# A change to a kernel

A Trainium2 kernel in raw Bass. Each change is traced through the code before it is run; then its result is given, and at the end why.

## The inputs

From the reference program:

~~~python
kernel_name = 'mk_macaron_d1_jaxref_r8_122c66'
~~~

The reference program's inputs, by name, type and shape:

~~~text
L0_attn_x: float32 [4, 512, 512]
L0_attn_Wq: float32 [512, 4096]
L0_attn_Wk: float32 [512, 1024]
L0_attn_Wv: float32 [512, 1024]
L0_attn_Wo: float32 [4096, 512]
L0_attn_bo: float32 [512]
L0_ffn_Wq: float32 [64, 512]
L0_ffn_Wr: float32 [48, 64]
L0_ffn_aux_keys: float32 [128, 64]
L0_ffn_aux_values: float32 [128, 512]
L0_ffn_Wvd: float32 [32, 512]
L0_ffn_Wvu: float32 [512, 32]
L0_ffn_Wu1: float32 [128, 512]
L0_ffn_bu1: float32 [128]
L0_ffn_Wu2: float32 [1, 128]
L0_ffn_bu2: float32 [1]
L0_ffn_gate_w1: float32 []
L0_ffn_gate_bias: float32 []
L0_ffn_log_rel: float32 [128]
~~~

## The kernel

This version passes the check below. Parts that the changes do not touch are left out, as marked.

~~~python
from contextlib import ExitStack
import concourse.bass as bass
from concourse import mybir
ALU = mybir.AluOpType
ACT = mybir.ActivationFunctionType
F32 = mybir.dt.float32
BF16 = mybir.dt.bfloat16
F16 = mybir.dt.float16
AX_X = mybir.AxisListType.X
P = 128
B, T, C = 4, 512, 512
NT = B * T // P
TB = T // P
CC = C // P
G, HG, D = 8, 4, 128
# ... lines 16 to 22 left out
NROPE = 4
# ... lines 24 to 29 left out
NB = 20
TURNS = [(0, 13), (13, 20)]
def high(i, j):
    return i + 3 * j
def low(i, j):
    return 7 + 3 * i + j
NU = B * G
NS = NU * HG
PIECES = ["K", "Q0", "Q1", "V", "Q2", "Q3"]
KINDS = PIECES + ["W0", "W1", "W2", "W3"]
NRAW = 8
PE_A = {6: [("QRY", 0, 0)], 7: [("SCR", 0, 0)], 9: [("SCR", 0, 1)], 10: [("HID", 0, 0)], 12: [("HOUT", 0, 0), ("ET", 0, 0)],
        18: [("AUX", 0, 0), ("AUX", 0, 1)], 20: [("AUX", 0, 2), ("AUX", 0, 3)]}
PE_B = {15: [("QRY", 1, 0)], 16: [("SCR", 1, 0)], 22: [("SCR", 1, 1)], 28: [("HID", 1, 0)], 30: [("ET", 1, 0), ("HOUT", 1, 0)]}
DVE_A = {0: [("nrm", 0, 0)], 1: [("nrm", 0, 1)], 2: [("nrm", 0, 2)],
         3: [("nrm", 0, 3)], 6: [("qlo", 0, 0)], 7: [("scr", 0, 0)], 8: [("top", 0, 0)], 9: [("scr", 0, 1)],
         10: [("top", 0, 1)], 12: [("hout", 0, 0), ("g1", 0, 0), ("et", 0, 0)],
         14: [("g2", 0, 0)], 16: [("g3", 0, 0)],
         18: [("aux", 0, 0), ("mom", 1, 0), ("aux", 0, 1), ("mom", 1, 1)],
         20: [("aux", 0, 2), ("mom", 1, 2), ("aux", 0, 3), ("mom", 1, 3), ("var", 1, 0)],
         22: [("std", 1, 0), ("nrm", 1, 0)], 23: [("nrm", 1, 1)], 24: [("nrm", 1, 2)], 25: [("nrm", 1, 3)]}
DVE_B = {6: [("var", 2, 0)], 8: [("std", 2, 0), ("nrm", 2, 0)], 9: [("nrm", 2, 1)],
         10: [("nrm", 2, 2)], 11: [("nrm", 2, 3)],
         15: [("qlo", 1, 0)], 16: [("scr", 1, 0)], 17: [("top", 1, 0)], 22: [("scr", 1, 1)], 23: [("top", 1, 1)],
         30: [("et", 1, 0), ("hout", 1, 0)]}
ACT_A = {0: [("hi", 0, 0)], 1: [("hi", 0, 1)], 2: [("hi", 0, 2)], 3: [("hi", 0, 3)], 4: [("xup", 0, 0), ("xup", 0, 1)],
         5: [("xup", 0, 2), ("xup", 0, 3)], 6: [("qhi", 0, 0)], 10: [("gelu", 0, 0)], 11: [("exp", 0, 0)], 12: [("et", 0, 0)],
         13: [("gexp", 0, 0)], 15: [("gexp", 0, 1)], 21: [("root", 1, 0)], 22: [("hi", 1, 0)], 23: [("hi", 1, 1)],
         24: [("hi", 1, 2)], 25: [("hi", 1, 3)]}
ACT_B = {7: [("root", 2, 0)], 8: [("hi", 2, 0)], 9: [("hi", 2, 1)], 10: [("hi", 2, 2)], 11: [("hi", 2, 3)],
         13: [("xup", 2, 0), ("xup", 2, 1)], 15: [("qhi", 1, 0), ("xup", 2, 2), ("xup", 2, 3)], 25: [("exp", 1, 0)],
         28: [("gelu", 1, 0)], 30: [("et", 1, 0)]}
POOL_A = {0: [("lo", 0, 0)], 1: [("lo", 0, 1)], 2: [("lo", 0, 2)], 3: [("lo", 0, 3)],
          22: [("lo", 1, 0)], 23: [("lo", 1, 1)], 24: [("lo", 1, 2)], 25: [("lo", 1, 3)],
          26: [("bob", 1, 0), ("bob", 1, 1)], 27: [("bob", 1, 2), ("bob", 1, 3)]}
POOL_B = {8: [("lo", 2, 0)], 9: [("lo", 2, 1)], 10: [("lo", 2, 2)], 11: [("lo", 2, 3)]}
# ... lines 66 to 72 stand in the diff
    if b >= 1:
        out += [(name, k, b - 1, i) for name, k, i in table_b.get(u, [])]
    if b + 1 < B:
        out += [(name, k, b + 1, i) for name, k, i in table_a.get(u, [])]
    return out
def queries_of(n, h):
    q = (n, h + 2) if h < 2 else (n + 1, h - 2)
    return [("Q",) + q + (0,)] if q[0] < NU else []
def rest_of(n, h):
    r = {0: [("O", n - 2, 2, 0)], 1: [("K", n + 1, 0, 0), ("O", n - 2, 3, 0)], 2: [("O", n - 1, 0, 0)],
         3: [("V", n + 1, 0, 0), ("O", n - 1, 1, 0)]}[h]
    return [t for t in r if 0 <= t[1] < NU]
HEAD = ([("LT", 0, 0, i) for i in range(4)] + [("QRY", 0, 0, 0), ("SCR", 0, 0, 0), ("SCR", 0, 0, 1), ("HID", 0, 0, 0), ("HOUT", 0, 0, 0),
        ("ET", 0, 0, 0), ("MEAN", 0, 0, 0)] + [("AUX", 0, 0, i) for i in range(4)] + [("LT", 1, 0, i) for i in range(4)])
FIRST = [("V", 0, 0, 0), ("K", 0, 0, 0), ("Q", 0, 0, 0), ("Q", 0, 1, 0)]
LAST = [("O", NU - 2, 2, 0), ("O", NU - 2, 3, 0)] + [("O", NU - 1, i, 0) for i in range(4)]
APART = (1, B - 1, 3)
TAIL = ([(("AUX", 1, 0, i), 4 + i) for i in range(4)] + [(("LT", 2, 3, i), i) for i in range(4)]
# ... lines 91 to 102 stand in the diff
        n, h = divmod(s, HG)
        out = out + queries_of(n, h) + side(PE_A, PE_B, s) + rest_of(n, h)
    return out + LAST
RING = ring()
BANK = {t: i % 4 for i, t in enumerate(RING)}
BEFORE = {t: RING[i - 4] if i >= 4 else None for i, t in enumerate(RING)}
holds = {BANK[t]: t for t in RING[-4:]}
for t_, k_ in TAIL:
    BANK[t_] = k_
    BEFORE[t_] = holds.get(k_, ("ATT", NS - 1, 0, 0))
    holds[k_] = t_
PREPARED = {"pe": ["rk", "rmat", "wqT", "u1T", "v2"], "act": ["rk", "wq sums", "wq rows", "wq", "b0", "b1", "wu1", "v2"],
            "dve": ["wq scales", "wq", "b0", "b1", "u1T", "v2"]}
def prepared(engine, what):
    return PREPARED[engine].index(what) + 1
REFILL = {0: [(1, "Q1"), (-1, "W3")], 1: [(1, "Q2"), (1, "V")], 2: [(1, "Q3"), (2, "K"), (0, "W0")],
          3: [(2, "Q0"), (0, "W1"), (0, "W2")]}
HEAD_ITEMS = ([(0, k) for k in ("K", "Q0", "V", "Q1", "Q2", "Q3", "W0", "W1", "W2", "W3")]
              + [(1, k) for k in PIECES])
STAGED = [(1, k) for k in PIECES]
FROM_STAGING = [(1, k) for k in PIECES[:4]]
def refills(s):
    n, h = divmod(s, HG)
    out = []
    if s == NS - 1:
        out = [(NU - 1, "W3")]
    return out + [(n + d, kind) for d, kind in REFILL[h] if 0 <= n + d < NU and (n + d, kind) not in FROM_STAGING]
def made(s):
    return [it for it in refills(s) if it[0] < G and it not in HEAD_ITEMS]
ITEMS = list(HEAD_ITEMS)
MADE_AT = [-1] * len(ITEMS)
for s_ in range(NS):
    for it_ in made(s_):
        ITEMS.append(it_)
        MADE_AT.append(s_)
ITEM = {it: r for r, it in enumerate(ITEMS)}
# ... lines 139 to 141 left out
def macaron_kernel(nc: bass.Bass, x, wqkv, wo, bo, cosq, sinq, cosk, sink,
# ... lines 143 to 145 left out
    with ctx:
# ... lines 147 to 150 left out
        def sem(name):
            return ctx.enter_context(nc.semaphore(name))
        X = sb("X", [P, NT, C], F32)
# ... lines 154 to 158 left out
        wosp = sb("wosp", [P, 2, HG, 2, C], F16)
        kTh, kTl = sb("kTh", [P, 2, T], BF16), sb("kTl", [P, 2, T], F16)
        vh, vl = sb("vh", [P, 2, TB, D], BF16), sb("vl", [P, 2, TB, D], F16)
        qTh, qTl = sb("qTh", [P, HG, T], BF16), sb("qTl", [P, HG, T], F16)
        t1, t2 = sb("t1", [P, NROPE, T], F32), sb("t2", [P, NROPE, T], F32)
# ... lines 164 to 167 left out
        oTf = sb("oTf", [P, HG * T], F32)
        oTh = oTf[:, :].bitcast(BF16).rearrange("p (m h t) -> p m h t", m=2, h=HG)
        oTl = sb("oTl", [P, 2, HG, T], F16)
# ... lines 171 to 205 left out
        gT = sb("gT", [P, T], F32)
        lv, nv = sb("lv", [P, 2, NT], F32), sb("nv", [P, 2, NT], F32)
        lsum, lmean = sb("lsum", [P, 2], F32), sb("lmean", [P, 2], F32)
        gl, gv = sb("gl", [P, 2, NT], F32), sb("gv", [P, 2, NT], F32)
        gt, gt2, gt3 = (sb(n, [P, NT], F32) for n in ("gt", "gt2", "gt3"))
        rsc = sb("rsc", [P, TB, NSLOT], F32)
        mr = sb("mr", [P, TB, NSLOT], F32)
        asc = sb("asc", [P, 2, TB, NSLOT], F32)
        m8 = sb("m8", [P, TB, 8], F32)
        mnr, sm, gs = sb("mnr", [P, 2, NT], F32), sb("sm", [P, 2, NT], F32), sb("gs", [P, 2, NT], F32)
        e0h, e0l = sb("e0h", [P, T], BF16), sb("e0l", [P, T], F16)
        rawf = raw[:, :, :].rearrange("p r n -> p (r n)")
        XF = rawf[:, 0:2 * C * CC // 2].bitcast(F16).rearrange("p (m t) -> p m t", m=2 * CC)
        e1h = rawf[:, 2048:3072].bitcast(BF16).rearrange("p (b t) -> p b t", b=B)
        e1l = rawf[:, 3072:4096].bitcast(F16).rearrange("p (b t) -> p b t", b=B)
        PJ = pb("PJ", [P, 4, T], F32)
        SC = pb("SC", [P, 3, T], F32)
        PV = pb("PV", [P, T], F32)
        SCf = SC[:, :, :].rearrange("p b n -> p (b n)")
        ld_x = {n: sem(f"ld_x{n}") for n in (0, 2, 4, 8, 12)}
        ld_fr, ld_fq, ld_fu, ld_fv, ld_fs = sem("ld_fr"), sem("ld_fq"), sem("ld_fu"), sem("ld_fv"), sem("ld_fs")
        ld_t, st_out = sem("ld_t"), sem("st_out")
        ln_x = {where: sem(f"ln_x{where}") for where in ("hl", 0, 1)}
        ld_r = [sem(f"ld_r{k}") for k in range(NRAW)]
        ld_s = {k: sem(f"ld_s{k}") for k in KINDS}
        st_w = {k: sem(f"st_w{k}") for k in KINDS}
        cst0, cst = sem("cst0"), sem("cst")
        dch = sem("dch")
        fs_pe, fs_act, fs_dve, fu_lo = sem("fs_pe"), sem("fs_act"), sem("fs_dve"), sem("fu_lo")
        a_tot = sem("a_tot")
        ln_m, ln_v, ln_sd, ln_h, ln_t, ln_hi, ln_lo = (
            [sem(f"{n}{k}") for k in range(3)] for n in ("ln_m", "ln_v", "ln_sd", "ln_h", "ln_t", "ln_hi", "ln_lo"))
        x_ab, x_up = ({k: sem(f"{n}{k}") for k in (0, 2)} for n in ("x_ab", "x_up"))
        bo_add, ln_log = sem("bo_add"), sem("ln_log")
        (q_ps, q_hi, q_lo, u_ps, u_g, u_l, u_d, g_lv, g_ln, g_sum, g_ps, g_mean, r_sc, r_use, r_mn, r_e, r_t, r_hi, r_lo,
         r_aux, r_gs, r_xd) = (
# ... lines 242 to 248 stand in the diff
        rope_mul, rope_sum = sem("rope_mul"), sem("rope_sum")
        rope_hi, rope_lo = sem("rope_hi"), sem("rope_lo")
        v_hi, v_lo = sem("v_hi"), sem("v_lo")
        s_sc, d_min, a_exp = sem("s_sc"), sem("d_min"), sem("a_exp")
        d_rec, a_norm = sem("d_rec"), sem("a_norm")
        a_ph, d_pl = sem("a_ph"), sem("d_pl")
        p_turned = [[sem(f"p_turned{m}{r}") for r in range(2)] for m in range(2)]
        s_pv, o_hi, o_lo = sem("s_pv"), sem("o_hi"), sem("o_lo")
        o_add = sem("o_add")
        x_v = x.rearrange("(n p) c -> p n c", p=P)
        out_v = out.rearrange("(n p) c -> p n c", p=P)
        def bank(task):
            k = BANK[task]
            if k < 4:
                return PJ[:, k, :]
            return SC[:, k - 4, :] if k < 7 else PV[:, :]
        def score_bank(f, bb, i):
            if f == 0 and bb == 0 and i % 2:
                return SC[:, 1 + i // 2, 0:2 * NSLOT]
            if (f, bb, i) == APART:
                return bank(("SCT", f, bb, i))[:, 0:2 * NSLOT]
            return bank(("SCR", f, bb, i // 2))[:, 2 * NSLOT * (i % 2):2 * NSLOT * (i % 2 + 1)]
        def apart(f, bb):
            return (f, bb) in ((0, 0), (1, B - 1))
        def query_bank(f, bb, j):
            if j and apart(f, bb):
                return PV[:, 0:2 * P] if f == 0 else bank(("QRT", f, bb, 1))[:, 0:2 * P]
            if apart(f, bb):
                return bank(("QRY", f, bb, 0))[:, 0:2 * P]
            return bank(("QRY", f, bb, 0))
        def query_columns(f, bb, j):
            return slice(2 * P * j, 2 * P * (j + 1)) if apart(f, bb) else slice(0, T)
        def query_tiles(f, bb, j):
            return 4 * bb + (2 * j + 2 if apart(f, bb) else 4)
        QUERIES = [(0, 0), (0, 1), (0, 2), (1, 0), (0, 3), (1, 1), (1, 2), (1, 3)]
        def rope_index(kind, n, idx):
            return 5 * n if kind == "K" else 5 * n + idx + 1
        def taken(n):
            return (r_xa[1], BY_ACT.index(n) + 1) if n in BY_ACT else (r_xd[1], BY_DVE.index(n) + 1)
# ... lines 288 to 317 left out
        def weight_slot(kind, n):
            if kind[0] == "W":
                return wosp[:, n % 2, int(kind[1]), :, :]
            return wsp[:, PIECES.index(kind), :, :]
        def made_slot(kind, n):
            if (n, kind) not in STAGED:
                return weight_slot(kind, n)
            k = PIECES.index(kind)
# ... lines 326 to 328 left out
        def loads_before(kind, n):
            e = 1 if (1, kind) in STAGED and (1, kind) not in FROM_STAGING else 0
            return 0 if n == 1 else n - G + e
        def kept_at(kind, n):
            return kept[n % G, KINDS.index(kind), :, :, :]
        def raw_source(kind, n):
            if kind[0] == "W":
                return wo[n % G, :, int(kind[1]), :]
            return wqkv[n % G, :, PIECES.index(kind), :, :].rearrange("p c d -> p (c d)")
# ... lines 338 to 366 left out
        def landed(k, bb, i):
            where = staging(k, i)
            return ln_x[where], 16 * (turns[where].index((k, bb, i)) + 1)
# ... lines 370 to 377 left out
        def _(sp):
            def raw_load(r):
                n, kind = ITEMS[r]
                if r >= NRAW:
                    sp.wait_ge(w_lo, r - NRAW + 1)
                sp.dma_start(raw[:, r % NRAW, :], raw_source(kind, n)).then_inc(ld_r[r % NRAW], 16)
            def load_x(n, k):
                sp.dma_start(X[:, n:n + k, :], x_v[:, n:n + k, :]).then_inc(ld_x[n], 16)
            for dst, src in ((fwrT[:, :], f_wrT), (fkeyT[:, :], f_keyT), (fwr[:, :], f_wr)):
                sp.dma_start(dst, src).then_inc(ld_fr, 16)
            sp.dma_start(fwq, f_wq).then_inc(ld_fq, 16)
            sp.dma_start(fwu1T, f_wu1T.rearrange("(c p) n -> p c n", p=P)).then_inc(ld_fu, 16)
            load_x(4, 4)
            for dst, src in ((fvalT, f_valT.rearrange("(c p) n -> p c n", p=P)),
                             (fwvdT[:, :, :], f_wvdT.rearrange("(c p) n -> p c n", p=P)), (fwvuT, f_wvuT)):
                sp.dma_start(dst, src).then_inc(ld_fv, 16)
# ... lines 394 to 397 left out
            def keep(r):
                n, kind = ITEMS[r]
                sp.wait_ge(w_lo, r + 1)
                sp.dma_start(kept_at(kind, n), made_slot(kind, n)).then_inc(st_w[kind], 16)
            def load_kept(n, kind):
                sem_, val = weight_used(kind, n)
                sp.wait_ge(sem_, val)
                if n < G + 2:
                    sp.wait_ge(st_w[kind], 32 if n == 1 else 16 * G)
                if loads_before(kind, n):
                    sp.wait_ge(ld_s[kind], 16 * loads_before(kind, n))
                sp.dma_start(weight_slot(kind, n), kept_at(kind, n)).then_inc(ld_s[kind], 16)
            def turn(s, r):
                par = s % 2
                k0, k1 = TURNS[r]
                sp.wait_ge(a_ph, 4 * s + 4)
                sp.wait_ge(d_pl, 4 * s + 2 * r + 2)
                sp.dma_start_transpose(pT[:, par, k0:k1, :], phl[:, par, k0:k1, :].rearrange("p k t -> p (k t)")
                                       ).then_inc(p_turned[par][r], 16)
            def turn_normal(k, bb, i):
                both = XF if k == 2 else XT[:, bb % 2, :, :]
                if i == 0:
                    if k == 0 and bb >= 2:
                        sp.wait_ge(s_q, 4 * G * (bb - 1))
                    if k == 1:
                        sp.wait_ge(u_ps[0], bb + 1)
                        sp.wait_ge(q_ps[0], 4 * bb + 4)
                    if k == 2:
                        sp.wait_ge(w_lo, len(ITEMS))
                        if bb:
                            sp.wait_ge(u_ps[1], bb)
                            sp.wait_ge(q_ps[1], 4 * bb)
                sp.wait_ge(ln_lo[k], 4 * bb + i + 1)
                sp.dma_start_transpose(both[:, :, lo_slice(i)], halves_of(k, i)).then_inc(ln_x[staging(k, i)], 16)
            raw_load(2)
            raw_load(3)
            for r in range(4, NRAW):
                raw_load(r)
            for dst, src in ((ck[:, :], cosk), (sk[:, :], sink), (cq[:, :], cosq), (sq[:, :], sinq),
                             (bob[:, :], bo.to_broadcast([P, C]))):
                sp.dma_start(dst, src).then_inc(ld_t, 16)
            for r in range(NHEAD):
                keep(r)
                raw_load(r + NRAW)
            for s in range(NS):
                for n, kind in refills(s):
                    if n >= G or (n, kind) in STAGED:
                        load_kept(n, kind)
                for r in range(NHEAD, len(ITEMS)):
                    if KEEP_AT[r] == s:
                        keep(r)
                for r in range(NHEAD + NRAW, len(ITEMS)):
                    if RAW_AT[r] == s:
                        raw_load(r)
                if s:
                    turn(s - 1, 0)
# ... lines 454 to 470 stand in the diff
            nc.gpsimd.memset(maskw[:, :], 0.0)
            nc.gpsimd.memset(eps[:, :], EPS)
            nc.gpsimd.memset(ones[:, :], 1.0).then_inc(cst0, 1)
            pool.wait_ge(cst0, 1)
            nc.gpsimd.affine_select(out=ident[:, :], in_=ident[:, :], compare_op=ALU.not_equal, fill=1.0,
                                    base=0, pattern=[[-1, P]], channel_multiplier=1)
            nc.gpsimd.affine_select(out=maskw[:, T - P:T], in_=maskw[:, T - P:T], compare_op=ALU.is_ge, fill=MASKED,
                                    base=0, pattern=[[-1, P]], channel_multiplier=1).then_inc(cst, 1)
            def parts(k):
                return [slice(i * T // k, (i + 1) * T // k) for i in range(k)]
            def add_bias(bb, i):
                if bb == 0 and i == 0:
                    pool.wait_ge(ld_t, 80)
                pool.wait_ge(ln_h[1], 4 * bb + 4)
                n = 4 * bb + i
                for c in parts(1):
                    ins = nc.gpsimd.tensor_tensor(X[:, n, c], X[:, n, c], bob[:, c], ALU.add)
                ins.then_inc(bo_add, 1)
            def normal_lo(k, bb, i):
                both = halves_of(k, i)
                pool.wait_ge(ln_hi[k], 4 * bb + i + 1)
                hi, lo, x_ = both[:, 0:C], both[:, C:2 * C], normal_of(k, bb, i)
                for c in parts(1):
                    ins = nc.gpsimd.tensor_tensor(lo[:, c], x_[:, c], hi[:, c], ALU.subtract)
                ins.then_inc(ln_lo[k], 1)
            def weight_low(r):
                n, kind = ITEMS[r]
                w = made_slot(kind, n)
                if r < NSPLIT:
                    pool.wait_ge(ld_r[r], 16)
                    nc.gpsimd.tensor_copy(w[:, 0, :].bitcast(BF16), raw[:, r, :]).then_inc(w_own, 1)
                    pool.wait_ge(w_own, r + 1)
                else:
                    pool.wait_ge(w_hi, r - NSPLIT + 1)
                for c in parts(1):
                    ins = nc.gpsimd.tensor_tensor(w[:, 1, c], raw[:, r % NRAW, c], w[:, 0, c].bitcast(BF16), ALU.subtract)
                ins.then_inc(w_lo, 1)
            def rope(kind, n, idx):
# ... lines 509 to 511 left out
                for c in parts(1):
                    ins = nc.gpsimd.tensor_tensor(t1[:, j, c], t1[:, j, c], t2[:, j, c], ALU.add)
# ... lines 514 to 516 left out
                for c in parts(1):
                    ins = nc.gpsimd.tensor_tensor(lo[:, c], t1[:, j, c], hi[:, c], ALU.subtract)
                ins.then_inc(rope_lo, 1)
            def out_lo(s):
                n, h = divmod(s, HG)
# ... lines 522 to 539 left out
            pool.wait_ge(r_mn[0], 2)
            for n in range(4):
                nc.gpsimd.tensor_scalar(X[:, n, :], X[:, n, :], xa[:, 0, n:n + 1], xb[:, 0, n:n + 1], ALU.mult,
                                        ALU.add).then_inc(x_up[0], 1)
            pool.wait_ge(r_mn[0], 4)
            for r in range(NSPLIT):
                weight_low(r)
            pool.wait_ge(r_gs[0], 1)
            for r in range(NSPLIT, 6):
                weight_low(r)
            pool.wait_ge(ln_h[1], 4)
            for r in range(6, BYDVE[0]):
                weight_low(r)
            pool.wait_ge(w_lo, BYDVE[-1] + 1)
            weight_low(BYDVE[-1] + 1)
            pool.wait_ge(rope_lo, 2)
            weight_low(BYDVE[-1] + 2)
            rope("Q", 0, 1)
            for r in range(BYDVE[-1] + 3, NHEAD):
                weight_low(r)
            for s in range(NS):
                n, h = divmod(s, HG)
                if s >= 2:
                    out_lo(s - 2)
                for _, m, idx, _ in queries_of(n, h):
                    rope("Q", m, idx)
                for stage, k, bb, i in side(POOL_A, POOL_B, s):
                    if stage == "bob":
                        add_bias(bb, i)
                    if stage == "lo":
                        normal_lo(k, bb, i)
                for kind, m, _, _ in rest_of(n, h):
                    if kind == "K":
                        rope("K", m, 0)
                if s < TB:
                    add_bias(0, s)
                for it in made(s):
# ... lines 577 to 586 stand in the diff
            for n in (0, 2):
                act.dma_start(X[:, n:n + 2, :], x_v[:, n:n + 2, :]).then_inc(ld_x[n], 16)
            for dst, src in ((lrb[:, :], f_lr.to_broadcast([P, NSLOT])), (bu1[:, :], f_bu1), (wu2T[:, :], f_wu2T),
                             (bu2[:, :], f_bu2.to_broadcast([P, 1])), (gw[:, :], f_gw.to_broadcast([P, 1])),
                             (gb[:, :], f_gb.to_broadcast([P, 1]))):
                act.dma_start(dst, src).then_inc(ld_fs, 16)
            LOGS = "natural_log_exp_and_others"
            def root(k, call, c0, c1):
                c = slice(c0, c1)
                act.wait_ge(ln_v[k], 3 if k == 0 and call else call + 1)
                nc.scalar.activation(lvar[:, k, c], mv[:, k, c, 1], ACT.Ln, bias=eps[:, 0:1]).then_inc(ln_log, 1)
                roots[0] += 1
                act.wait_ge(ln_log, roots[0])
                nc.scalar.activation(rstd[:, k, c], lvar[:, k, c], ACT.Exp, scale=-0.5).then_inc(ln_sd[k], 1)
            def turned_hi(k, bb, i):
                hi, _ = xt_of(k, bb)
                act.wait_ge(ln_t[k], i + 1)
                if k == 1 and i == 0:
                    act.wait_ge(u_ps[0], 1)
                    act.wait_ge(q_ps[0], 4)
                if k == 2 and i == 0:
                    act.wait_ge(u_ps[1], bb)
                    act.wait_ge(q_ps[1], 4 * bb)
                nc.scalar.copy(hi[:, :, lo_slice(i)], bank(("LT", k, bb, i)).rearrange("p (c t) -> p c t", c=CC)
                               ).then_inc(ln_hi[k], 1)
            def normal_hi(k, bb, i):
                f = 0 if k < 2 else 1
                act.wait_ge(ln_h[k], 4 * bb + i + 1)
                if i == 0:
                    used = bb + 1 if k == 1 else bb
                    if used:
                        act.wait_ge(r_t[f], 4 * used)
                where = staging(k, i)
                j = turns[where].index((k, bb, i))
                if j:
                    act.wait_ge(ln_x[where], 16 * j)
                nc.scalar.copy(halves_of(k, i)[:, 0:C], normal_of(k, bb, i)).then_inc(ln_hi[k], 1)
            def base(k, bb, i):
# ... lines 625 to 627 left out
                nc.scalar.activation(X[:, n, :], X[:, n, :], ACT.Identity, bias=xb[:, k, n:n + 1],
                                     scale=xa[:, k, n:n + 1]).then_inc(x_up[k], 1)
            def query_hi(f, bb, j=0):
                act.wait_ge(q_ps[f], query_tiles(f, bb, j))
                k = QUERIES.index((f, bb))
# ... lines 633 to 637 left out
            def gelu(f, bb, loaded=False):
# ... lines 639 to 644 left out
                nc.scalar.activation(gT[:, :], bank(("HID", f, bb, 0)), ACT.Gelu_apprx_tanh,
# ... lines 646 to 656 left out
            def e_hi(f, bb, tiles=range(TB)):
# ... lines 658 to 661 left out
                nc.scalar.copy(e_of(f, bb)[0][:, c], bank(("ET", f, bb, 0))[:, c]).then_inc(r_hi[f], len(tiles))
            def gate_exp(j, c0, c1):
                act.wait_ge(g_ex, j + 1)
                nc.scalar.activation(gt2[:, c0:c1], gt[:, c0:c1], ACT.Exp, scale=-1.0).then_inc(g_exd, 1)
# ... lines 666 to 672 left out
            def rope(kind, n, idx):
# ... lines 674 to 676 left out
                nc.scalar.copy(hi, t1[:, r % NROPE, :]).then_inc(rope_hi, 1)
            def value_hi(n):
                act.wait_ge(s_v, n + 1)
                nc.scalar.copy(vh[:, n % 2, :, :],
                               bank(("V", n, 0, 0)).rearrange("p (a d) -> p a d", a=TB)).then_inc(v_hi, 1)
            def out_hi(s):
                n, h = divmod(s, HG)
# ... lines 684 to 691 left out
            def exps(s):
                par = s % 2
                for k, tiles in enumerate(SBANKS):
# ... lines 695 to 700 left out
            def p_hi(s):
# ... lines 702 to 705 left out
                for i in range(TB):
                    w = (i + 1) * P
                    nc.scalar.activation(phl[:, par, high(i, 0):high(i, i) + 1:3, :],
                                         p[:, par, SOFF[i]:SOFF[i] + w].rearrange("p (k t) -> p k t", t=P), ACT.Copy,
                                         scale=ri[:, par, i:i + 1]).then_inc(a_ph, 1)
            def total(n, func, sums_):
# ... lines 712 to 715 left out
                nc.scalar.activation(t2[:, j % NROPE, :], X[:, n, :], func, bias=X[:, n, 0:1], scale=-1.0,
# ... lines 717 to 730 left out
            nc.scalar.activation(t1[:, 0, :], fwq, ACT.Abs, accum_out=fql[:, 0:1]).then_inc(fs_act, 1)
            turned_hi(0, 0, 0)
            act.wait_ge(fs_dve, prepared("dve", "wq scales"))
            nc.scalar.activation(t1[0:BOT, 1, :], fwq[0:BOT, :], ACT.Copy, scale=fqr[0:BOT, 0:1]).then_inc(fs_act, 1)
# ... lines 735 to 740 left out
            nc.scalar.activation(bh[:, 0:NSLOT], SC[:, 1, 0:NSLOT], ACT.Copy, scale=fqs[:, 0:1]).then_inc(fs_act, 1)
            nc.scalar.activation(bh[:, NSLOT:2 * NSLOT], fkeyT[:, :], ACT.Copy, scale=fqs[:, 0:1]).then_inc(fs_act, 1)
# ... lines 743 to 777 left out
            for s in range(NS):
                n, h = divmod(s, HG)
# ... lines 780 to 789 left out
                        normal_hi(k, bb, i)
                    if stage == "xup":
                        base(k, bb, i)
                    if stage == "qhi":
                        query_hi(k, bb)
                    if stage == "gelu":
                        gelu(k, bb)
                    if stage == "exp":
                        exps_ffn(k, bb)
                    if stage == "et":
                        e_hi(k, bb)
                    if stage == "gexp":
                        gate_exp(2 * bb + i, 4 * bb, 4 * bb + 4)
                for kind, m, _, _ in rest_of(n, h):
                    if kind == "K":
                        rope("K", m, 0)
                    if kind == "V":
                        value_hi(m)
                for it in made(s):
                    weight_high(ITEM[it])
            def tail_sigmoid(j, c0, c1):
                c = slice(c0, c1)
                act.wait_ge(g_ex, j + 1)
                nc.scalar.activation(gt2[:, c], gt[:, c], ACT.Exp, scale=-1.0).then_inc(g_act, 1)
                act.wait_ge(g_act, 2 * (j - 8) + 1)
                nc.scalar.activation(gt2[:, c], gt2[:, c], ACT.Ln, bias=1.0).then_inc(g_act, 1)
                act.wait_ge(g_act, 2 * (j - 8) + 2)
                nc.scalar.activation(gt2[:, c], gt2[:, c], ACT.Exp, scale=-1.0).then_inc(g_exd, 1)
            out_hi(NS - 2)
            tail_sigmoid(8, 0, 12)
            out_hi(NS - 1)
            bb = B - 1
            def squares(i):
                n = 4 * bb + i
                act.wait_ge(o_add, 4 * (NU - 1) + i + 1)
                nc.scalar.activation(t2[:, i, :], X[:, n, :], ACT.Square, bias=X[:, n, 0:1], scale=-1.0,
                                     accum_out=z2[:, i:i + 1]).then_inc(a_z, 1)
# ... lines 827 to 834 stand in the diff
            root(2, bb, 12, 14)
            squares(3)
            root(2, bb + 1, 14, 16)
            turned_hi(2, bb, 0)
            turned_hi(2, bb, 1)
            turned_hi(2, bb, 2)
            turned_hi(2, bb, 3)
            query_hi(1, bb, 0)
            logs(1)
            query_hi(1, bb, 1)
            nc.scalar.preload_act_table(ACT.Gelu_apprx_tanh)
            for i in range(TB):
                base(2, bb, i)
            gelu(1, bb, True)
            tail_sigmoid(9, 0, 12)
            exps_ffn(1, bb, (0, 1))
            exps_ffn(1, bb, (2,))
            gated(0)
            gated(1)
            exps_ffn(1, bb, (3,))
            tail_sigmoid(10, 12, NT)
# ... lines 856 to 863 stand in the diff
        def _(dve):
            chain = [0]
            def link(ins):
                chain[0] += 1
                ins.then_inc(dch, 1)
                dve.wait_ge(dch, chain[0])
            def moments(k, n):
                nc.vector.bn_stats(st[:, k, n, :], X[:, n, :]).then_inc(ln_m[k], 1)
            def variance(k, c0, c1):
                tiles = [n for n in range(c0, c1) if k or n not in BYACT]
                dve.wait_ge(ln_m[k], c1 - 4 if k == 1 else (c1 - len(BYACT) if k == 0 and c1 == NT else c1))
                for n in tiles:
                    ins = nc.vector.bn_aggr(mv[:, k, n, :], st[:, k, n, :])
                ins.then_inc(ln_v[k], 1)
            def deviation(k, call, c0, c1):
                c = slice(c0, c1)
                var = mv[:, k, c, 1]
                dve.wait_ge(ln_sd[k], call + 1)
                link(nc.vector.tensor_tensor(nw[:, k, c], rstd[:, k, c], rstd[:, k, c], ALU.mult))
                link(nc.vector.scalar_tensor_tensor(out=nw[:, k, c], in0=var, scalar=EPS, in1=nw[:, k, c],
                                                    op0=ALU.add, op1=ALU.mult))
                link(nc.vector.tensor_scalar(nw[:, k, c], nw[:, k, c], -0.5, 1.5, ALU.mult, ALU.add))
                link(nc.vector.tensor_tensor(rstd[:, k, c], rstd[:, k, c], nw[:, k, c], ALU.mult))
            def base_factors(k, c0, c1):
                c = slice(c0, c1)
                nc.vector.tensor_scalar(xa[:, k, c], rstd[:, k, c], 0.5, 1.0, ALU.mult, ALU.add)
                nc.vector.scalar_tensor_tensor(out=xb[:, k, c], in0=mv[:, k, c, 0], scalar=-0.5,
                                               in1=rstd[:, k, c], op0=ALU.mult, op1=ALU.mult).then_inc(x_ab[k], 1)
            def normal(k, bb, i):
                n = 4 * bb + i
                if k < 2 and bb == 0:
                    if k == 1:
                        dve.wait_ge(ln_t[0], i + 1)
                elif not by_pe(k, bb):
                    users = hb_users[i % 2]
                    j = users.index((k, bb, i))
# ... lines 900 to 902 left out
                nc.vector.tensor_scalar(normal_of(k, bb, i), X[:, n, :], mv[:, k, n, 0:1], rstd[:, k, n:n + 1],
                                        ALU.subtract, ALU.mult).then_inc(ln_h[k], 1)
            def turned_lo(k, bb, i):
                hi, lo = xt_of(k, bb)
                dve.wait_ge(ln_hi[k], (0 if k < 2 else 4 * bb) + i + 1)
                nc.vector.tensor_tensor(lo[:, :, lo_slice(i)],
                                        bank(("LT", k, bb, i)).rearrange("p (c t) -> p c t", c=CC),
                                        hi[:, :, lo_slice(i)], ALU.subtract).then_inc(ln_lo[k], 1)
            def take_scores(f, bb, tiles):
                i0, i1 = tiles[0], tiles[-1] + 1
                if len(tiles) == 2:
                    both = bank(("SCR", f, bb, i0 // 2)).rearrange("p (t n) -> p t n", t=2)
# ... lines 915 to 921 left out
                nc.vector.scalar_tensor_tensor(out=rsc[:, ts, :], in0=both[:, :, 0:NSLOT], scalar=RDIM ** -0.5, in1=lr,
                                               op0=ALU.mult, op1=ALU.add)
# ... lines 924 to 931 left out
            def top(f, bb, tiles):
# ... lines 933 to 941 left out
                for i in tiles:
                    n = 4 * bb + i
                    ins = nc.vector.tensor_tensor_reduce(
                        out=asc[:, f, i, :], in0=asc[:, f, i, :], in1=mr[:, i, :], scale=1.0, scalar=3e38,
                        op0=ALU.add, op1=ALU.min, accum_out=mnr[:, f, n:n + 1])
                ins.then_inc(r_mn[f], len(tiles))
            def learned(f, bb):
                dve.wait_ge(u_l[f], bb + 1)
                nc.vector.tensor_scalar(gl[:, f, 4 * bb:4 * bb + 4], bank(("HOUT", f, bb, 0))[:, 0:TB], bu2[:, 0:1],
                                        None, ALU.add).then_inc(u_d[f], 1)
            def e_lo(f, bb, tiles=range(TB)):
# ... lines 953 to 955 left out
                nc.vector.tensor_tensor(el[:, c], bank(("ET", f, bb, 0))[:, c], eh[:, c], ALU.subtract
# ... lines 957 to 965 left out
            def log_mean(f):
                dve.wait_ge(g_ps[f], 1)
                w = TAU_HIGH - TAU_LOW
                nc.vector.tensor_scalar(lmean[:, f:f + 1], bank(("MEAN", f, 0, 0))[:, 0:1], 2 * w / (B * T), 2 * w * 1e-6,
                                        ALU.mult, ALU.add).then_inc(g_mean[f], 1)
                dve.wait_ge(g_mean[f], 1)
                link(nc.vector.reciprocal(lmean[:, f:f + 1], lmean[:, f:f + 1]))
                link(nc.vector.tensor_scalar(nv[:, f, :], lv[:, f, :], lmean[:, f:f + 1], -TAU_LOW / w, ALU.mult, ALU.add))
            def gate_1(f, c0, c1, u):
                c = slice(c0, c1)
# ... lines 976 to 981 left out
            def gate_2(f, c0, c1):
                c = slice(c0, c1)
                link(nc.vector.scalar_tensor_tensor(out=gt3[:, c], in0=gt2[:, c], scalar=2.5 / (TAU_HIGH - TAU_LOW),
                                                    in1=nv[:, f, c], op0=ALU.mult, op1=ALU.add))
                link(nc.vector.tensor_scalar(gt3[:, c], gt3[:, c], 0.0, 1.0, ALU.max, ALU.min))
                link(nc.vector.tensor_scalar(gt[:, c], gt3[:, c], gw[:, 0:1], gb[:, 0:1], ALU.mult, ALU.add))
                nc.vector.tensor_scalar_max(gt[:, c], gt[:, c], -40.0).then_inc(g_ex, 1)
            def gate_3(c0, c1):
                c = slice(c0, c1)
                link(nc.vector.scalar_tensor_tensor(out=gt3[:, c], in0=gt2[:, c], scalar=EARLY_EXIT, in1=gt2[:, c],
                                                    op0=ALU.is_ge, op1=ALU.mult))
            def inverse_sums(f, c0, c1, e):
                dve.wait_ge(r_e[f], 4 * e)
                link(nc.vector.reciprocal(sm[:, f, c0:c1], sm[:, f, c0:c1]))
            def scales(f, c0, c1):
                c = slice(c0, c1)
                nc.vector.scalar_tensor_tensor(out=gs[:, f, c], in0=sm[:, f, c], scalar=0.5, in1=gt3[:, c],
                                               op0=ALU.mult, op1=ALU.mult).then_inc(r_gs[f], 1)
            def aux_add(f, bb, i, gates):
                n = 4 * bb + i
                dve.wait_ge(r_aux[f], n + 1 if f == 0 else GATED.index(n) + 1)
                dve.wait_ge(x_up[2 * f], n + 1)
                dve.wait_ge(r_gs[f], gates)
                nc.vector.scalar_tensor_tensor(out=X[:, n, :], in0=bank(("AUX", f, bb, i)), scalar=gs[:, f, n:n + 1],
                                               in1=X[:, n, :], op0=ALU.mult, op1=ALU.add).then_inc(r_xd[f], 1)
            def rope(kind, n, idx):
# ... lines 1008 to 1016 left out
                q = bank((kind, n, idx, 0))
                nc.vector.tensor_tensor(t1[:, j, :], q, c_[:, :], ALU.mult)
# ... lines 1019 to 1028 left out
            def rope_total(r):
                dve.wait_ge(rope_mul, r + 1)
                nc.vector.tensor_tensor(t1[:, r, :], t1[:, r, :], t2[:, r, :], ALU.add).then_inc(rope_sum, 1)
            def rope_low(r, hi, lo):
                dve.wait_ge(rope_hi, r + 1)
                nc.vector.tensor_tensor(lo, t1[:, r, :], hi, ALU.subtract).then_inc(rope_lo, 1)
            def value_lo(n):
                dve.wait_ge(v_hi, n + 1)
                nc.vector.tensor_tensor(vl[:, n % 2, :, :], bank(("V", n, 0, 0)).rearrange("p (a d) -> p a d", a=TB),
                                        vh[:, n % 2, :, :], ALU.subtract).then_inc(v_lo, 1)
            def project_add(n, i):
                t = TB * (n // G) + i
                dve.wait_ge(s_o, 4 * n + i + 1)
                if n % G == 0:
# ... lines 1043 to 1045 left out
                nc.vector.tensor_tensor(X[:, t, :], bank(("O", n, i, 0)), X[:, t, :], ALU.add).then_inc(o_add, 1)
                if n % G == G - 1:
                    dve.wait_ge(o_add, 4 * n + i + 1)
                    moments(2, t)
            def minima(s):
# ... lines 1051 to 1053 left out
                for k, tiles in enumerate(SBANKS):
                    dve.wait_ge(s_sc, 3 * s + k + 1)
                    for i in tiles:
                        w = (i + 1) * P
                        ins = nc.vector.tensor_tensor_reduce(
                            out=p[:, par, SOFF[i]:SOFF[i] + w], in0=SCf[:, SOFF[i]:SOFF[i] + w],
                            in1=maskw[:, T - w:T], scale=1.0, scalar=3e38, op0=ALU.add, op1=ALU.min,
# ... lines 1061 to 1074 left out
            def moments_of_sums():
# ... lines 1076 to 1078 left out
                nc.vector.tensor_tensor(mv[:, 0, c, 0], X[:, c, 0], s1[:, 0, c], ALU.subtract)
# ... lines 1080 to 1082 left out
            def aux_first(i):
                dve.wait_ge(r_aux[0], i + 1)
                dve.wait_ge(x_up[0], i + 1)
                dve.wait_ge(r_gs[0], 1)
                nc.vector.scalar_tensor_tensor(out=X[:, i, :], in0=bank(("AUX", 0, 0, i)), scalar=gs[:, 0, i:i + 1],
                                               in1=X[:, i, :], op0=ALU.mult, op1=ALU.add,
                                               accum_out=s1[:, 1, i:i + 1]).then_inc(r_xd[0], 1)
            def variance_of_squares():
# ... lines 1091 to 1093 left out
                link(nc.vector.tensor_tensor(dm[:, 1, c], X[:, c, 0], mv[:, 1, c, 0], ALU.subtract))
# ... lines 1095 to 1106 left out
            def score_weights_lo():
                for k, whole in enumerate((SC[:, 1, 0:NSLOT], fkeyT[:, :])):
# ... lines 1109 to 1188 left out
            for s in range(NS):
                n, h = divmod(s, HG)
# ... lines 1191 to 1250 left out
            def project_last(i):
# ... lines 1252 to 1254 left out
                nc.vector.scalar_tensor_tensor(out=X[:, t, :], in0=bank(("O", n, i, 0)), scalar=1.0, in1=X[:, t, :],
                                               op0=ALU.mult, op1=ALU.add, accum_out=z1[:, i:i + 1]).then_inc(o_add, 1)
            def variance_of_squares(i0, i1):
# ... lines 1258 to 1260 left out
                link(nc.vector.tensor_tensor(zm[:, i], X[:, c, 0], mv[:, 2, c, 0], ALU.subtract))
# ... lines 1262 to 1291 left out
            def add(n):
# ... lines 1293 to 1305 left out
            add(3)
            dve.wait_ge(g_exd, 11)
            gate_2(1, 12, NT)
            add(4)
# ... lines 1310 to 1313 left out
            for n in BY_DVE[2:]:
                add(n)
        @block.tensor
        def _(pe):
# ... lines 1318 to 1330 left out
            def turn_tile(k, bb, i):
                free(("LT", k, bb, i))
                pe.wait_ge(ln_h[k], 4 * bb + i + 1)
                src, dst = normal_of(k, bb, i), bank(("LT", k, bb, i))
# ... lines 1335 to 1356 left out
            def hidden(f, bb):
# ... lines 1358 to 1361 left out
                for c in range(CC):
                    ins = mm3(bank(("HID", f, bb, 0)), uh[:, c, :], ul[:, c, :], hi[:, c, :], lo[:, c, :],
                              c == 0, c == CC - 1)
                ins.then_inc(u_ps[f], 1)
            def hidden_out(f, bb):
                free(("HOUT", f, bb, 0))
                pe.wait_ge(u_g[f], bb + 1)
                for i in range(TB):
                    ins = mm(bank(("HOUT", f, bb, 0))[:, i:i + 1], gT[:, lo_slice(i)], wu2T[:, :], start=True, stop=True)
                ins.then_inc(u_l[f], 1)
            def mean(f):
                free(("MEAN", f, 0, 0))
                pe.wait_ge(g_sum[f], 1)
                mm(bank(("MEAN", f, 0, 0))[:, 0:1], ones[:, :], lsum[:, f:f + 1], start=True, stop=True).then_inc(g_ps[f], 1)
            def turn_e(f, bb):
                free(("ET", f, bb, 0))
                for i in range(TB):
                    pe.wait_ge(r_e[f], 4 * bb + i + 1)
                    nc.tensor.transpose(bank(("ET", f, bb, 0))[:, lo_slice(i)], asc[:, f, i, :], ident[:, :]
                                        ).then_inc(r_t[f], 1)
            def auxiliary(f, bb, i):
                free(("AUX", f, bb, i))
                eh, el = e_of(f, bb)
                pe.wait_ge(r_lo[f], 4 * bb + i + 1)
                mm3(bank(("AUX", f, bb, i)), eh[:, lo_slice(i)], el[:, lo_slice(i)], v2h[:, :], v2l[:, :],
                    True, True).then_inc(r_aux[f], 1)
            def ffn_task(task):
# ... lines 1389 to 1403 left out
                if kind == "AUX":
                    auxiliary(k, bb, i)
            def piece_ready(n, kind):
                if n < G and ((n, kind) not in STAGED or (n, kind) in FROM_STAGING):
# ... lines 1408 to 1413 left out
            def project_out(n, idx, heads):
                ts = lo_slice(idx)
                for h in heads:
                    wh, wl = halves(f"W{h}", n)
                    ins = mm3(bank(("O", n, idx, 0)), oTh[:, n % 2, h, ts], oTl[:, n % 2, h, ts], wh, wl,
                              h == 0, h == HG - 1)
                return ins
            def project_values(n, tiles):
# ... lines 1422 to 1424 left out
                out_ = bank(("V", n, 0, 0))
                xh, xl = xt_of(1, n // G)
# ... lines 1427 to 1434 left out
            def project(kind, n, idx):
                task = (kind, n, idx, 0)
                free(task)
                b = n // G
                out_ = bank(task)
                xh, xl = xt_of(1, b)
                if n % G == 0 and kind == "K":
# ... lines 1442 to 1453 left out
                else:
                    if idx == 0:
                        pe.wait_ge(o_lo, 4 * n + 4)
                        for h in range(HG):
                            piece_ready(n, f"W{h}")
                    project_out(n, idx, range(HG)).then_inc(s_o, 1)
            def attend(s):
                n, h = divmod(s, HG)
# ... lines 1462 to 1476 left out
            def scores(s):
                n, h = divmod(s, HG)
                pe.wait_ge(rope_lo, rope_index("Q", n, h) + 1)
                for k, tiles in enumerate(SBANKS):
# ... lines 1481 to 1499 left out
            for c in range(CC):
                ins = nc.tensor.transpose(SC[:, 2, c * BOT:(c + 1) * BOT], t1[0:BOT, 1, c * P:(c + 1) * P], ident[0:BOT, 0:BOT])
# ... lines 1502 to 1530 left out
            for s in range(NS):
                n, h = divmod(s, HG)
# ... lines 1533 to 1544 left out
            for h in range(HG):
                piece_ready(NU - 1, f"W{h}")
            pe.wait_ge(o_lo, NS - 2)
            for task in LAST[2:4]:
                free(task)
                project_out(NU - 1, task[2], range(HG - 2))
            attend(NS - 1)
            for task in LAST[4:]:
                free(task)
                project_out(NU - 1, task[2], range(HG - 2))
            pe.wait_ge(o_lo, NS)
            for task in LAST[2:]:
                project_out(NU - 1, task[2], range(HG - 2, HG)).then_inc(s_o, 1)
            for task, _ in TAIL:
                if task == ("LT", 2, B - 1, 2):
                    free(task)
                    for _ in range(6):
                        mm(bank(task), v2h[:, 0:P], v2h[:, :], start=True, stop=True)
                ffn_task(task)
def kernel(**inputs):
# ... lines 1565 to 1569 left out
    wq = a["L0_attn_Wq"].reshape(CC, P, G, HG, D)[..., perm].transpose(2, 1, 3, 0, 4)
    wk = a["L0_attn_Wk"].reshape(CC, P, G, D)[..., perm].transpose(2, 1, 0, 3)
    wv = a["L0_attn_Wv"].reshape(CC, P, G, D).transpose(2, 1, 0, 3)
    parts = {"K": wk, "V": wv, **{f"Q{h}": wq[:, :, h] for h in range(HG)}}
    wqkv = np.stack([parts[k] for k in PIECES], axis=2)
    wo = a["L0_attn_Wo"].reshape(G, HG, D, C).transpose(0, 2, 1, 3)
# ... lines 1576 to 1595 left out
    kept = nc.dram_tensor("kept", (G, len(KINDS), P, 2, 512), F16, kind="Internal").ap()
# ... lines 1597 to 1599 left out
~~~

## The check

Each version is built for the chip and then run in the instruction-level simulator with its race detector on. The run must end, and the outputs must be finite and agree with the reference within bounds. A version can fail by a data race, a semaphore race, a deadlock, NaN or inf, wrong values, a read of memory that it has not written, or a refusal by the build. The simulator fills memory that was never written with NaN and refuses most reads of bytes that still belong to an earlier tile.

## Change 1, to the kernel above

~~~diff
--- before.py
+++ after.py
@@ -66,7 +66,6 @@
 SP_A = {1: [("turn", 0, 0)], 2: [("turn", 0, 1)], 3: [("turn", 0, 2)], 4: [("turn", 0, 3)],
         23: [("turn", 1, 0)], 24: [("turn", 1, 1)], 25: [("turn", 1, 2)], 26: [("turn", 1, 3)]}
 SP_B = {9: [("turn", 2, 0)], 10: [("turn", 2, 1)], 11: [("turn", 2, 2)], 13: [("turn", 2, 3)]}
-STORE_AT = 18
 def side(table_a, table_b, s):
     b, u = divmod(s, G * HG)
     out = []
@@ -91,12 +90,11 @@
         + [(("QRY", 1, 3, 0), 0), (("QRT", 1, 3, 1), 1), (("SCR", 1, 3, 0), 2), (("MEAN", 1, 0, 0), 0), (("SCR", 1, 3, 1), 3),
            (("SCT",) + APART, 1), (("HID", 1, 3, 0), 0), (("HOUT", 1, 3, 0), 2)]
         + [(("AUX", 1, n // 4, n % 4), k) for n, k in ((4, 0), (5, 3), (6, 4))] + [(("ET", 1, 3, 0), 1)]
-        + [(("AUX", 1, n // 4, n % 4), k) for n, k in ((7, 5), (8, 2), (9, 7), (10, 6), (12, 0), (13, 1), (14, 3), (15, 4),
-                                                       (11, 5))])
+        + [(("AUX", 1, n // 4, n % 4), k) for n, k in ((7, 5), (8, 2), (12, 6), (13, 7), (14, 0), (15, 1),
+                                                       (9, 6), (10, 7), (11, 0))])
 GATED = [4 * task[2] + task[3] for task, _ in TAIL if task[0] == "AUX"]
-BY_ACT = [0, 1, 2, 5, 6, 7, 8, 9]
-EARLY = [(0, 3), (5, 8), (8, 10)]
-BY_DVE = [3, 4, 12, 13, 14, 15, 10, 11]
+BY_ACT = [0, 1, 2]
+BY_DVE = [3, 4, 12, 13, 14, 15, 5, 6, 7, 8, 9, 10, 11]
 def ring():
     out = HEAD + FIRST
     for s in range(NS):
@@ -242,7 +240,7 @@
             [sem(f"{n}{f}") for f in range(2)]
             for n in ("q_ps", "q_hi", "q_lo", "u_ps", "u_g", "u_l", "u_d", "g_lv", "g_ln", "g_sum", "g_ps", "g_mean", "r_sc", "r_use",
                       "r_mn", "r_e", "r_t", "r_hi", "r_lo", "r_aux", "r_gs", "r_xd"))
-        r_xa, st_add = {1: sem("r_xa1")}, sem("st_add")
+        r_xa, r_xp = {1: sem("r_xa1")}, sem("r_xp")
         g_ex, g_exd, g_act, a_z = sem("g_ex"), sem("g_exd"), sem("g_act"), sem("a_z")
         w_hi, w_lo, w_own = sem("w_hi"), sem("w_lo"), sem("w_own")
         s_q, s_k, s_v, s_o = sem("s_q"), sem("s_k"), sem("s_v"), sem("s_o")
@@ -454,17 +452,14 @@
                     turn(s - 1, 1)
                 for _, k, bb, i in side(SP_A, SP_B, s):
                     turn_normal(k, bb, i)
-                if s >= G * HG and s % (G * HG) == STORE_AT:
-                    c0, c1 = EARLY[s // (G * HG) - 1]
-                    sp.wait_ge(x_up[2], c1)
-                    sp.dma_start(out_v[:, c0:c1, :], X[:, c0:c1, :]).then_inc(st_out, 16)
             turn(NS - 1, 0)
             turn(NS - 1, 1)
-            for c0, c1 in ((3, 5), (12, 13), (13, 14), (15, 16), (10, 12)):
+            for c0, c1 in ((12, 13), (13, 14), (15, 16), (0, 5), (5, 8), (8, 12)):
                 sp.wait_ge(r_xd[1], BY_DVE.index(c1 - 1) + 1)
+                if c0 == 0:
+                    sp.wait_ge(r_xp, len(BY_ACT))
                 sp.dma_start(out_v[:, c0:c1, :], X[:, c0:c1, :]).then_inc(st_out, 16)
-            sp.wait_ge(st_out, 16 * (len(EARLY) + 6))
-            sp.wait_ge(st_add, 16 * len(BY_ACT))
+            sp.wait_ge(st_out, 16 * 7)
         @block.gpsimd
         def _(pool):
             nc.gpsimd.memset(ident[:, :], 0.0)
@@ -577,10 +572,10 @@
                     weight_low(ITEM[it])
             out_lo(NS - 2)
             out_lo(NS - 1)
-            pool.wait_ge(st_out, 16 * len(EARLY))
-            for n in BY_ACT:
-                pool.wait_ge(r_xa[1], BY_ACT.index(n) + 1)
-                pool.dma_start(out_v[:, n:n + 1, :], X[:, n:n + 1, :], accum_op=ALU.add).then_inc(st_add, 16)
+            for k, n in enumerate(BY_ACT):
+                pool.wait_ge(x_up[2], n + 1)
+                pool.wait_ge(r_xa[1], k + 1)
+                nc.gpsimd.tensor_tensor(X[:, n, :], X[:, n, :], t1[:, k, :], ALU.add).then_inc(r_xp, 1)
         @block.scalar
         def _(act):
             roots, totals = [0], [0]
@@ -827,8 +822,7 @@
             def gated(n):
                 act.wait_ge(r_aux[1], GATED.index(n) + 1)
                 act.wait_ge(r_gs[1], 1)
-                act.wait_ge(st_out, 16 * len(EARLY))
-                nc.scalar.activation(X[:, n, :], bank(("AUX", 1, n // 4, n % 4)), ACT.Copy,
+                nc.scalar.activation(t1[:, BY_ACT.index(n), :], bank(("AUX", 1, n // 4, n % 4)), ACT.Copy,
                                      scale=gs[:, 1, n:n + 1]).then_inc(r_xa[1], 1)
             for i in range(3):
                 squares(i)
@@ -856,8 +850,6 @@
             gated(2)
             e_hi(1, bb)
             tail_sigmoid(11, 12, NT)
-            for n in BY_ACT[3:]:
-                gated(n)
             act.wait_ge(r_xd[1], BY_DVE.index(14) + 1)
             act.dma_start(out_v[:, 14:15, :], X[:, 14:15, :]).then_inc(st_out, 16)
         @block.vector
~~~

### Trace

1. Hunks in order.
 - (a) `STORE_AT` is deleted.
 - (b) The last nine `TAIL` entries get a new order and banks: 7:5, 8:2, 12:6, 13:7, 14:0, 15:1, 9:6, 10:7, 11:0. `BY_ACT` shrinks to 0, 1, 2, `EARLY` goes, and `BY_DVE` grows to thirteen tiles.
 - (c) `st_add` is replaced by `r_xp`.
 - (d) SP loses the three early stores. Its closing stores become 12, 13, 15, 0-4, 5-7, 8-11, with a final wait of `16 * 7`.
 - (e) Pool loses the accumulating DMAs and gets three `tensor_tensor` adds into `X` from `t1`.
 - (f) `gated` writes `t1[:, 0..2, :]` instead of `X` and loses its `st_out` wait.
 - (g) ACT loses the loop `for n in BY_ACT[3:]`.

2. Are tiles partitioned between the two lists? `BY_ACT` holds 0, 1, 2. `BY_DVE` holds 3, 4, 12, 13, 14, 15, 5 to 11. Together that is 16 distinct tiles. Visible calls are `gated(0)`, `gated(1)`, `gated(2)`, then `add(3)`, `add(4)` and `for n in BY_DVE[2:]: add(n)`. Each tile is handled once, in list order, so `taken(n)` yields counts that match the increments on `r_xa[1]` and `r_xd[1]`.

3. Does the count on `r_aux[1]` still follow PE order? `GATED` is computed from `TAIL`: 0, 1, 2, 3, 4, 5, 6, 7, 8, 12, 13, 14, 15, 9, 10, 11. PE walks the same `TAIL`, so tile 12 waits for 10, tile 15 for 13, tile 9 for 14 and tile 11 for 16.

4. Banks, by the `BEFORE`/`holds` loop.
 - AUX 0 to 3 hold banks 4 to 7. AUX 4 takes 0 (after HID), AUX 5 takes 3, AUX 6 takes 4 after AUX 0, and ET takes 1.
 - New part: 7 on bank 5 after AUX 1; 8 on bank 2 after HOUT; 12 on bank 6 after AUX 2; 13 on bank 7 after AUX 3; 14 on bank 0 after AUX 4; 15 on bank 1 after ET; 9 on 6 after 12; 10 on 7 after 13; 11 on 0 after 14.
 - `BEFORE` is rebuilt from the same list, and `auxiliary` begins with `free(("AUX", f, bb, i))`. The body of `free` is left out, but every predecessor is of a kind met before (an AUX tile, HOUT, ET).
 - The Trainium skill's PSUM page says that two engines on one bank and quadrant at once collide. Here PE returns to bank 6 only after ACT's third `r_xa`, and again only after DVE's `add(12)`.

5. Can the new order close a cycle?
 - PE at AUX 12 needs `gated(2)`. ACT reaches that after `tail_sigmoid(10, 12, NT)`, which needs `g_ex` 11. DVE waits for `g_exd` 11 after `add(3)`, and from PE `add(3)` needs only `r_aux` 4.
 - PE at AUX 14 needs `add(4)`, which needs `r_aux` 5. AUX 4 stands before ET in `TAIL`.
 - AUX 12 to 15 also need `r_lo[1]` 13 to 16, produced from ET after ACT's `e_hi(1, bb)`. ET precedes all four on PE.
 - AUX 9 needs `add(12)`. DVE takes 12 first in `BY_DVE[2:]`, on `r_aux` 10, before it asks for tile 9. AUX 10 needs `add(13)` and AUX 11 needs `add(14)`, both already passed.
 - Tiles 5 to 8 stay longer in banks 3, 4, 5 and 2, but no later task takes those banks. Lines 1310-1313 are left out; the shown order leaves no backward dependence.

6. Is `t1` free when ACT writes slots 0, 1 and 2?
 - Shape: `t1` is `[P, NROPE, T]` F32 with `NROPE = 4` and T = C = 512, so `t1[:, k, :]` matches an `X` row.
 - Last rope users are DVE/ACT/Pool rotations that end with `rope_lo`. `scores(s)` waits `rope_lo >= rope_index("Q", n, h) + 1`; at n = 15, h = 3 that is 79 + 1 = 80, which covers all 16 × 5 rotations. ACT's `out_hi(NS - 1)` handles the product of that last score chain, and `gated(0)` comes far later on ACT. Rope reads by Pool and DVE are therefore ordered ahead.
 - Printed tail scratch: `squares` writes `t2`, not `t1`. Lines 1262-1291 on DVE are left out; nothing printed uses `t1` after the ropes.

7. Pool's adds. At k = 0: `x_up[2] >= 1`, `r_xa[1] >= 1`, then it reads `X[:, 0, :]` and `t1[:, 0, :]`. At k = 2 both counts are 3. ACT's `base(2, ...)` increments `x_up[2]` tile by tile, so tile n's base is complete at n + 1. Slot `BY_ACT.index(n)` equals k. All operands are SBUF F32, which Pool may reach; PSUM is read only by ACT. The three adds touch different tiles, so Pool needs no wait between them. In-place input and output are the same elements.

8. What did the removed `st_out` waits protect? They kept `gated` from overwriting `X` under the early base stores, and kept the accumulating DMA behind those stores. Neither the early stores nor the accumulating DMAs remain, so nothing they guarded is left. Each output row is now stored once.

9. Stores.
 - Waits on `r_xd[1]`: tile 12 → 3, 13 → 4, 15 → 6, range 0-4 → 2 plus `r_xp` 3, range 5-7 → 9, range 8-11 → 13. DVE order makes 9 cover 5, 6, 7 and 13 cover 8 to 11.
 - Range 0-4 holds Pool's 0, 1, 2 and DVE's 3, 4, all waited for.
 - ACT stores tile 14 on `r_xd[1] >= 5`, its exact index plus one.
 - Coverage is 12, 13, 14, 15, 0-4, 5-7, 8-11: all 16. Six SP stores and one ACT store give 112 = `16 * 7`, a full total, so sharing one semaphore is harmless.

10. Values: tile n still ends as `X + gs * aux`, formed as a rounded product in F32 and then an add. `gated` keeps `r_gs[1] >= 1`, and DVE's `aux_add` keeps its `x_up` and `r_gs` waits. The gate count that `add` passes is in left-out lines.

11. Removed names: `STORE_AT`, `EARLY` and `st_add` have no remaining printed use. `r_xp` is created before SP and Pool use it.

12. Weighing: no fault was found. The riskiest new access is ACT's write to `t1` at the tail, closed by `pe.wait_ge(rope_lo, rope_index("Q", n, h) + 1)` upstream of `out_hi(NS - 1)`. Pool's read is closed by `pool.wait_ge(r_xa[1], k + 1)`. The remaining doubt is a hidden tail user of `t1`. The forecast is that the version will pass.

Verdict before the run: it passes the check (chance of passing: 86 in 100).

### Result

The version passed the check. It also gave the right result on a Trainium2 chip.

## Why change 1 passed

A near version deadlocked:

~~~text
DeadlockException: Deadlock detected!
simulate(): machine quiescent with 5 timeline(s) still parked — deadlock:
  Core 0: DVE waits for PE, PE waits for DVE.
  Core 0: DVE is stuck at I-11286 (EventSemaphore, just before kernel.py:997): r_aux1 (Sem217) is 13 and must be >= 14. PE I-21792 (Matmult, kernel.py:1314) would add 1, but comes 3 instructions after I-21789, where PE is stuck; 2 more instructions would add to it.
  Core 0: PE is stuck at I-21789 (EventSemaphore, just before kernel.py:1312): r_xd1 (Sem221) is 4 and must be >= 7. DVE I-11287 (TensorScalarPtr, kernel.py:997) would add 1, but comes 1 instruction after I-11286, where DVE is stuck; 8 more instructions would add to it.
[cut]
~~~

From that version to this one:

~~~diff
--- before.py
+++ after.py
@@ -91,6 +91,6 @@
            (("SCT",) + APART, 1), (("HID", 1, 3, 0), 0), (("HOUT", 1, 3, 0), 2)]
         + [(("AUX", 1, n // 4, n % 4), k) for n, k in ((4, 0), (5, 3), (6, 4))] + [(("ET", 1, 3, 0), 1)]
-        + [(("AUX", 1, n // 4, n % 4), k) for n, k in ((7, 5), (8, 2), (9, 7), (10, 6), (12, 0), (13, 1), (14, 3), (15, 4),
-                                                       (11, 5))])
+        + [(("AUX", 1, n // 4, n % 4), k) for n, k in ((7, 5), (8, 2), (12, 6), (13, 7), (14, 0), (15, 1),
+                                                       (9, 6), (10, 7), (11, 0))])
 GATED = [4 * task[2] + task[3] for task, _ in TAIL if task[0] == "AUX"]
 BY_ACT = [0, 1, 2]
~~~

The easiest place to break was the cycle between PE, which reuses banks in `TAIL` order, and DVE, which drains them in `BY_DVE` order. DVE now takes 12, 13, 14, 15 before 5 to 11, so a tile from 12 to 15 must not sit on a bank that tile 5, 6, 7 or 8 still holds.

The line that keeps this right is `(7, 5), (8, 2), (12, 6), (13, 7), (14, 0), (15, 1)`. Tile 12 follows AUX 2 (`r_xa[1]` 3), tile 13 follows AUX 3 (`r_xd[1]` 1), tile 14 follows AUX 4 (`r_xd[1]` 2), and tile 15 follows ET. Then 9, 10 and 11 reuse the banks of 12, 13 and 14, which DVE drains at counts 3, 4 and 5.

The near version differs only in this last part of `TAIL`, and its fault there is `(14, 3), (15, 4)`. Bank 3 held AUX 5, seventh in `BY_DVE`: PE stands at `r_xd1` 4, needing 7. DVE has added 3, 4, 12 and 13 and wants tile 14, fourteenth in that version's `GATED`: `r_aux1` is 13, needing 14. Each waits for the other.

The deciding rule comes from the code and is confirmed by the message: where DVE itself drains a bank's previous tile, that tile must stand in `BY_DVE` before the new one and before every tile that PE makes after it.

The trace in hindsight. The forecast was right. Step 5 decided it, with the bank chain of step 4: it notes that tiles 5 to 8 keep banks 3, 4, 5 and 2 and that no later task takes them, which is exactly what the near version violated. Its counts recompute correctly. Step 6 is false in its numbers: `NU = B * G` is 32, so the last rotation wait is at n = 31, h = 3, where `rope_index` gives 159 and the wait is for 160, covering 32 × 5 rotations; a count of 80 would cover only half. The conclusion that the last `scores` wait covers every rotation still holds with the right numbers.

Step 12 names the `t1` write as the riskiest access; the near run shows the order of `TAIL` against `BY_DVE` was at least as delicate.

Steps 4 and 5 rest on left-out bodies of `free` and `add`, step 6 on left-out DVE lines and the body of `out_hi`, and step 10 on the left-out gate counts. The pass settles these doubts for the simulator, and the chip run gave the right result.

To carry over. When a change reorders which engine drains PSUM tiles, or in what order, list for each reused bank its previous tile, and check that the draining engine reaches that tile before it waits for the new one or for any tile that PE makes after it.
